# A change to a kernel

A Trainium2 kernel in raw Bass. Each change is traced through the code before it is run; then its result is given, and at the end why.

## The kernel

This version passes the check below. Parts that the changes do not touch are left out, as marked.

~~~python
from contextlib import ExitStack
import numpy as np
import concourse.bass as bass
from concourse import mybir
F32 = mybir.dt.float32
F32R = mybir.dt.float32r
BF16 = mybir.dt.bfloat16
I32 = mybir.dt.int32
ALU = mybir.AluOpType
ACT = mybir.ActivationFunctionType
AX = mybir.AxisListType
P = 128
B, T, C = 4, 256, 512
ROWS = B * T
NT = ROWS // P
KT = C // P
EPS = 1e-5
MASKED = -1e30
# ... lines 19 to 23 left out
NCL = 64
THRESHOLD = 0.01
TEMPERATURE = 0.1
MH, MP, MN, MG, MK = 128, 64, 128, 8, 4
PAIRS = MH // 2 // MG
NXT = MH * MP // P
GHEADS = MH // MG
BLK = 3 * P
# ... lines 32 to 46 left out
    pool.tensor_scalar(mv[:, t, 0:1], mv[:, t, 0:1], mv[:, t, 1:2], -1.0, ALU.mult, ALU.mult).then_inc(s["shift"], 1)
class Shared:
    pass
def build_layernorm(nc, sh, ctx, tag, bank0, n=NT, into=None, banks=2, xn=None):
    ln = Shared()
    ln.n = n
    ln.stats = ctx.enter_context(nc.sbuf_tensor(tag + "_stats", [P, NT, 6], F32))
    ln.mv = ctx.enter_context(nc.sbuf_tensor(tag + "_mv", [P, NT, 2], F32))
    ln.xn = xn
    if xn is None:
        ln.xn = ctx.enter_context(nc.sbuf_tensor(tag + "_xn", [P, 2, C], F32))
    ln.hi, ln.lo = into or [ctx.enter_context(nc.sbuf_tensor(tag + name, [P, KT, n * P], F32R))
                            for name in ("_xnT_hi", "_xnT_lo")]
    ln.bank0 = bank0
    ln.s = {k: sh.sem(f"{tag}_{k}") for k in ("stat", "veps", "rstd", "shift", "xn", "turned", "hi", "lo")}
    def stats_dve(dve, t):
        layernorm_stats(nc, dve, sh.x, t, ln.stats, ln.mv, ln.s, 0)
    def rstd_pool(pool, t):
        layernorm_rstd(pool, t, ln.mv, sh.mhalf, ln.s, 0)
    def normalize_act(act, t):
        act.wait_ge(ln.s["shift"], t + 1)
        at_least(act, ln.s["turned"], t - 1)
        act.activation(ln.xn[:, t % 2, :], sh.x[:, t, :], ACT.Identity, scale=ln.mv[:, t, 1:2],
                       bias=ln.mv[:, t, 0:1]).then_inc(ln.s["xn"], 1)
    def turn_pe(pe, t):
        pe.wait_ge(ln.s["xn"], t + 1)
        at_least(pe, ln.s["lo"], t + 1 - banks)
        for k in range(KT):
            last = pe.transpose(sh.ps[:, ln.bank0 + t % banks, k * P:(k + 1) * P],
                                ln.xn[:, t % 2, k * P:(k + 1) * P], sh.ident[:, :])
        last.then_inc(ln.s["turned"], 1)
    def place(t):
        return slice((t % ln.n) * P, (t % ln.n + 1) * P)
    def psum(t):
        return sh.ps[:, ln.bank0 + t % banks, :].rearrange("p (k c) -> p k c", k=KT)
    def hi_act(act, t):
        act.wait_ge(ln.s["turned"], t + 1)
        act.copy(ln.hi[:, :, place(t)], psum(t)).then_inc(ln.s["hi"], 1)
    def lo_dve(dve, t):
        dve.wait_ge(ln.s["hi"], t + 1)
        dve.tensor_tensor(ln.lo[:, :, place(t)], psum(t), ln.hi[:, :, place(t)].bitcast(F32),
                          ALU.subtract).then_inc(ln.s["lo"], 1)
    ln.stats_dve, ln.rstd_pool, ln.normalize_act = stats_dve, rstd_pool, normalize_act
    ln.turn_pe, ln.hi_act, ln.lo_dve, ln.place = turn_pe, hi_act, lo_dve, place
    return ln
def three_pass(pe, out, lhs, rhs, tiles=KT, fresh=True):
    for k in range(tiles):
        (lh, ll), (rh, rl) = lhs(k), rhs(k)
        pe.matmul(out, lh, rh, start=(fresh and k == 0), stop=False)
        pe.matmul(out, lh, rl, start=False, stop=False)
        last = pe.matmul(out, ll, rh, start=False, stop=(k == tiles - 1))
    return last
def build_attention(nc, sh, ins):
    with ExitStack() as ctx:
        def sb(name, shape, dt=F32):
            return ctx.enter_context(nc.sbuf_tensor("att_" + name, shape, dt))
        sem = lambda name: sh.sem("att_" + name)
        ps, x = sh.ps, sh.x
# ... lines 105 to 110 left out
        gate = sb("gate", [P, 1])
# ... lines 112 to 116 left out
        inner = ExitStack()
        def isb(name, shape, dt=F32):
            return inner.enter_context(nc.sbuf_tensor("att_" + name, shape, dt))
        with inner:
# ... lines 121 to 123 left out
            NRAW = 4
            wq_raw = isb("w_raw", [P, NRAW, C])
            wq_hi, wq_lo = isb("w_hi", [P, 3, KT, C], F32R), isb("w_lo", [P, 3, KT, C], F32R)
# ... lines 127 to 134 left out
            made, misc = sem("made"), sem("misc_in")
            pool_padded, dve_padded = sem("pool_padded"), sem("dve_padded")
            w_hi_done, w_lo_pool, w_lo_dve = sem("w_hi_done"), sem("w_lo_pool"), sem("w_lo_dve")
            pre_done = sem("pre_done")
            proj, roped, rope_added, v_done = sem("proj"), sem("roped"), sem("rope_added"), sem("v_done")
            turned, turn_out = sem("turned"), sem("turn_out")
# ... lines 141 to 158 left out
                def load_w(n):
                    c, k = chunks[n]
                    if n >= NRAW:
                        wait_lo(sp, n - NRAW + 1)
                    col = COLUMN[c] * C
                    sp.dma_start(wq_raw[:, n % NRAW, :], ins["w_attn_T"][k * P:(k + 1) * P, col:col + C])\
                      .then_inc(w_in[n % NRAW], 16)
# ... lines 166 to 475 left out
        w_raw = sb("wp_raw", [P, 2, C])
        w_hi, w_lo = sb("wp_hi", [P, KT, C], F32R), sb("wp_lo", [P, KT, C], F32R)
# ... lines 478 to 491 left out
        block = ctx.enter_context(nc.Block())
# ... lines 493 to 521 left out
        def _(sp):
            for k in range(KT):
                at_least(sp, wp_lo, k - 1)
                sp.dma_start(w_raw[:, k % 2, :], ins["w_proj_T"][k * P:(k + 1) * P, :]).then_inc(wp_in[k], 16)
        @block.gpsimd
        def _(pool):
            def split_w(k):
                pool.wait_ge(wp_in[k], 16)
                pool.tensor_copy(w_hi[:, k, :], w_raw[:, k % 2, :]).then_inc(wp_hi, 1)
                pool.wait_ge(wp_hi, k + 1)
                pool.tensor_tensor(w_lo[:, k, :], w_raw[:, k % 2, :], w_hi[:, k, :].bitcast(F32), ALU.subtract)\
                    .then_inc(wp_lo, 1)
# ... lines 534 to 700 left out
def ffn_parts(nc, sh, ctx, tag, m, ln, logit_banks, dense_banks):
    f = Shared()
# ... lines 703 to 709 stand in the diff
    LAST = 2 * SOFT + 2
# ... lines 711 to 714 left out
    def w_high(act, k):
        act.wait_ge(f.w_in, 16)
        act.copy(m.w_hi[:, k, :], m.w_raw[:, k, :]).then_inc(f.w_hi_done, 1)
    def w_low(engine, k):
# ... lines 719 to 733 stand in the diff
        three_pass(pe, bank, lambda k: (ln.hi[:, k, ln.place(t)], ln.lo[:, k, ln.place(t)]),
                   lambda k: (m.w_hi[:, k, :], m.w_lo[:, k, :]), fresh=False).then_inc(dense, 1)
    def turn_best(pe, h):
        pe.wait_ge(sm, SOFT * h + 6)
        pe.transpose(ps[0:NCL, ln.bank0, h * P:(h + 1) * P], m.best[:, h, :], sh.ident[:, :]).then_inc(best_T, 1)
    def spread_mask(pe):
        pe.wait_ge(sm, LAST)
        pe.matmul(ps[:, ln.bank0 + 1, :], m.chosen, sh.one_hot[:, :], start=True, stop=True).then_inc(mask_ps, 1)
    def exp_half(act, h):
        act.wait_ge(sm, SOFT * h + 2)
        act.activation(m.prob[:, half_of(h), :], m.prob[:, half_of(h), :], ACT.Exp, scale=1.0 / TEMPERATURE)\
           .then_inc(ex, 1)
    def wait_x(engine, t):
        engine.wait_ge(f.x_odd if t % 2 else f.x_even, t // 2 + 1)
    def add_part(engine, t):
        engine.wait_ge(dense_read, t + 1)
        engine.tensor_tensor(x[:, t, :], x[:, t, :], m.part[:, t % 4, :], ALU.add)\
# ... lines 751 to 757 stand in the diff
                          m.row[:, 0, rows].unsqueeze(2).broadcast_to([P, 4, NCL]), ALU.subtract).then_inc(sm, 1)
    def best_half(dve, h):
        rows, prob = half_of(h), m.prob[:, half_of(h), :]
        dve.wait_ge(ex, h + 1)
        dve.tensor_reduce(m.row[:, 1, rows], prob, AX.X, ALU.add).then_inc(sm, 1)
# ... lines 763 to 788 left out
    def rows_pool(pool):
# ... lines 790 to 814 stand in the diff
            ln.stats_dve(dve, t)
        for t in range(NT):
            if t + 3 < NT:
# ... lines 818 to 827 stand in the diff
        cluster_mask(dve)
# ... lines 829 to 832 left out
    def rows_act(act, between):
        ln.normalize_act(act, 0)
        for t in range(NT):
# ... lines 836 to 844 stand in the diff
    return f
def build_ffn(nc, sh, ins):
    with ExitStack() as ctx:
        def sb(name, shape, dt=F32):
            return ctx.enter_context(nc.sbuf_tensor("ffn1_" + name, shape, dt))
        sem = lambda name: sh.sem("ffn1_" + name)
        m = Shared()
        m.w_raw, m.w_hi, m.w_lo = sb("w_raw", [P, KT, C]), sb("w_hi", [P, KT, C], F32R), sb("w_lo", [P, KT, C], F32R)
        m.prob, m.row, m.best = sb("prob", [P, NT, NCL]), sb("row", [P, 4, NT]), sb("best", [P, 2, NCL])
        m.best_c, m.chosen = sb("best_c", [NCL, 1])[:, :], sb("chosen", [NCL, P], BF16)[:, :]
# ... lines 855 to 861 stand in the diff
        bias_in, bias_done = sem("bias_in"), sem("bias_done")
        ln = build_layernorm(nc, sh, ctx, "ffn1_ln", 6)
        f = ffn_parts(nc, sh, ctx, "ffn1", m, ln, (2, 1), (3, 4, 5, 0, 2))
# ... lines 865 to 876 stand in the diff
# ... lines 877 to 893 left out
            pool.affine_select(out=bias_low[:, :], in_=bias_low[:, :], compare_op=ALU.is_ge, fill=0.0,
                               base=-1, pattern=[[0, C]], channel_multiplier=1).then_inc(bias_done, 1)
            pool.wait_ge(bias_done, 6)
            pool.tensor_tensor(sh.bias_parts[:, :], bias[:, :], bias_low[:, :], ALU.add).then_inc(bias_done, 1)
            ln.rstd_pool(pool, 6)
            f.w_low(pool, 0)
            ln.rstd_pool(pool, 7)
# ... lines 901 to 907 stand in the diff
# ... lines 908 to 910 left out
        def _(act):
            def between(t):
                if t == 0:
                    act.wait_ge(c_in, 16)
                    act.copy(sh.c_hi[:, :, :], c_raw[:, :, :]).then_inc(c_done, 1)
                if 2 <= t < 2 + KT:
                    f.w_high(act, t - 2)
            f.rows_act(act, between)
        @block.vector
        def _(dve):
            f.rows_dve(dve, lambda t: None, lambda: None)
        @block.tensor
        def _(pe):
            def before_mask():
                pe.wait_ge(hot, 2)
            def before_logits():
                pe.wait_ge(c_done, 2)
            def before_dense():
                pe.wait_ge(bias_done, 7)
            f.rows_pe(pe, (), before_logits, before_dense, before_mask)
LEAD = 5
NEXT = [(kind, k) for k in range(1, PAIRS + 1) for kind in "xg"] + [("b", 0), ("c", 0)]
CONVS = [it for it in NEXT if it[0] != "g"]
RAW = 3
WCOLS = len(CONVS) * (MK + 1) + PAIRS
AUX = ([("out", 0, i) for i in range(2)] + [("cb", b) for b in range(B)] + [("out", 0, i) for i in (2, 3)]
# ... lines 937 to 942 stand in the diff
    order = [2 * NXT + 2 * MG, tile["b"](0, 0), tile["c"](0, 0), tile["x"](0, 0), tile["g"](0, 0)]
    for g in range(MG):
        for kind, k in NEXT:
# ... lines 946 to 949 left out
def build_mixer(nc, sh, ins, out):
    with ExitStack() as ctx:
        def sb(name, shape, dt=F32):
            return ctx.enter_context(nc.sbuf_tensor("mix_" + name, shape, dt))
        sem = lambda name: sh.sem("mix_" + name)
        ps, x = sh.ps, sh.x
        w_stream, wo_stream = ins["w_in_stream"], ins["w_out_T"]
        cum_rows = nc.dram_tensor("cum_rows", (MH, ROWS), F32, kind="Internal").ap()
        xnT_hi = sb("xnT_hi", [P, KT, ROWS], F32R)
        xnT_lo = sb("xnT_lo", [P, KT, ROWS], F32R)
        consts = sb("consts", [P, MG, WCOLS])
        lead_w = sb("lead_w", [P, 3 * (MK + 1)])
        norm_w = sb("norm_w", [P, MG, PAIRS])
        dt_rows = sb("dt_rows", [P, NT, MH])
        ncum_rows = sb("ncum_rows", [P, NT, MH])
        w_raw = sb("w_raw", [P, RAW, KT * P])
        w_split = sb("w_split", [P, 2, 2, KT, P], F32R)
# ... lines 967 to 1101 stand in the diff
        cur_norm = sb("cur_norm", [P, PAIRS])
# ... lines 1103 to 1105 left out
        spread = sb("spread", [P, 2, B, BLK])
        cb = sb("cb", [P, B, BLK])
        decay = sb("decay", [P, 2, B, BLK])
        xT = sb("xT", [P, 2, ROWS])
        x_dt = sb("x_dt", [P, NT, P])
        gated = sb("gated", [P, 2, ROWS])
        g_hi, g_lo = sb("g_hi", [P, 4, ROWS], F32R), sb("g_lo", [P, 4, ROWS], F32R)
        square = sb("square", [P, ROWS])
        squares = sb("squares", [P, ROWS])
# ... lines 1115 to 1120 left out
        spread_in = [sem(f"spread_in{a}") for a in range(2)]
        ones_made, cur_ready = sem("ones_made"), sem("cur_ready")
# ... lines 1123 to 1130 left out
        flat = lambda ap, letters: ap.rearrange(f"p {letters} -> p ({letters})")
        m = Shared()
        m.w_raw = flat(bcT[:, :, :], "a t").rearrange("p (k c) -> p k c", c=C)
        m.w_hi = flat(g_hi[:, 0:2, :], "s t").rearrange("p (k c) -> p k c", c=C)
        m.w_lo = flat(w_split[:, :, :, :, :], "h s k c").rearrange("p (k c) -> p k c", c=C)
        m.prob = flat(cb[:, :, :], "b c")[:, 0:NT * NCL].rearrange("p (t c) -> p t c", c=NCL)
# ... lines 1137 to 1146 stand in the diff
        def n_conv(g, item):
            return LEAD - 2 + len(CONVS) * g + CONVS.index(item)
# ... lines 1149 to 1177 left out
        def _(sp):
            def load_w(n, at):
                at_least(sp, w_lo_done, n - RAW)
                sp.dma_start(w_raw[:, at % RAW, :], w_stream[bass.ds(n, 1), :, :]).then_inc(w_arrived[at % RAW], 16)
# ... lines 1182 to 1185 left out
            def load_spread(g, k, a):
                head = GHEADS * g + 2 * k + a
# ... lines 1188 to 1194 stand in the diff
                    load_spread(g, 0, 0)
                    load_spread(g, 0, 1)
                w = ahead(last)
                for k in range(PAIRS):
# ... lines 1199 to 1210 left out
                    if more:
# ... lines 1212 to 1219 stand in the diff
                sp.dma_start(out[t * P:(t + 1) * P, :], x[:, t, :]).then_inc(stored, 16)
            sp.wait_ge(stored, 16 * NT)
        @block.gpsimd
        def _(pool):
            def split_w(n, at, uses):
                if not (isinstance(n, int) and n < 3):
                    pool.wait_ge(projected, 2 * (n - 2))
                pool.wait_ge(w_arrived[at % RAW], 16 * uses)
                raw = w_raw[:, at % RAW, :].rearrange("p (k c) -> p k c", c=P)
                one = ones1[:, 0:1].unsqueeze(2).broadcast_to([P, KT, P])
                pool.tensor_tensor(w_hi[:, at % 2, :, :], raw, one, ALU.mult).then_inc(w_hi_done, 1)
                pool.wait_ge(w_hi_done, n)
                pool.tensor_tensor(w_lo[:, at % 2, :, :], raw, w_hi[:, at % 2, :, :].bitcast(F32),
                                   ALU.subtract).then_inc(w_lo_done, 1)
            def raw_uses(at):
                return at // RAW + (1 if at % RAW else 0)
# ... lines 1236 to 1254 left out
            def add_square(g, k):
                if k:
                    pool.wait_ge(squared, PAIRS * g + k + 1)
                    pool.tensor_tensor(squares[:, :], squares[:, :], square[:, :], ALU.add).then_inc(summed, 1)
            def group_rstd(g, at):
                pool.wait_ge(aux_free, at)
                pool.tensor_tensor(rstd[:, :], rstd[:, :], sh.mhalf[:, 0:1].broadcast_to([P, NT]), ALU.pow)\
# ... lines 1262 to 1276 stand in the diff
                    mine = w[2 * k:2 * k + 2]
# ... lines 1278 to 1282 left out
                        add_square(g - 1, PAIRS - 1)
# ... lines 1284 to 1297 stand in the diff
                            f.w_low(pool, j)
                    gate_pair(g, k)
                    if more:
# ... lines 1301 to 1308 stand in the diff
            add_square(MG - 1, PAIRS - 1)
# ... lines 1310 to 1314 left out
        def _(act):
# ... lines 1316 to 1368 left out
            def body(g, first, last):
# ... lines 1370 to 1403 left out
                if not last:
                    for kind, dst in (("b", bT), ("c", cT)):
                        w, bias = cur_conv((kind, 0))
                        for half in range(2):
                            tap0(n_product(g, (kind, 0)), dst, w, bias, half, bank_of((kind, 0)))
# ... lines 1409 to 1419 stand in the diff
            over_groups(act, body)
# ... lines 1421 to 1425 left out
        def _(dve):
# ... lines 1427 to 1482 left out
            def body(g, first, last):
# ... lines 1484 to 1491 left out
                for k in range(PAIRS):
# ... lines 1493 to 1518 left out
                    for half in range(2):
                        dve.wait_ge(y_done, 2 * pair + half + 1)
                        cols = slice(half * 512, (half + 1) * 512)
                        dve.scalar_tensor_tensor(out=xT[:, k % 2, cols], in0=xT[:, k % 2, cols],
                                                 scalar=cur[:, d_col:d_col + 1], in1=ps[:, 4 + half, :],
                                                 op0=ALU.mult, op1=ALU.add).then_inc(y_skip, 1)
                if not last:
                    for kind, dst in (("b", bT), ("c", cT)):
                        for half in range(2):
# ... lines 1528 to 1536 stand in the diff
                take_out(TAIL, t, t, False)
# ... lines 1538 to 1548 left out
                dve.wait_ge(x_added, t + 1)
# ... lines 1550 to 1564 stand in the diff
                               lambda k: (w_hi[:, at % 2, k, :], w_lo[:, at % 2, k, :]),
                               lambda k: (xnT_hi[:, k, cols], xnT_lo[:, k, cols])).then_inc(projected, 1)
# ... lines 1567 to 1629 left out
            def body(g, first, last):
# ... lines 1631 to 1655 left out
                if not last:
# ... lines 1657 to 1664 stand in the diff
                if t == 4:
                    sum_squares(MG - 1, TAIL + 4)
# ... lines 1667 to 1673 stand in the diff
        sh.enter = ctx.enter_context
        sh.held = []
        def sem(name):
            sh.held.append(nc.alloc_semaphore(name=name))
            return sh.held[-1]
        sh.sem = sem
        sb = lambda name, shape, dt=F32: ctx.enter_context(nc.sbuf_tensor(name, shape, dt))
        sh.ps = ctx.enter_context(nc.psum_tensor("ps", [P, 8, 512], F32))
        sh.x = sb("x", [P, NT, C])
        sh.ident, sh.ident16 = sb("ident", [P, P]), sb("ident16", [P, P], BF16)
        sh.zeros = sb("zeros", [P, P], BF16)
        sh.mask_qk = sb("mask_qk", [P, P], BF16)
        sh.mhalf = sb("minus_half", [P, 1])
        sh.x_arrived = [sh.sem(f"x_arrived{t}") for t in range(NT)]
        def end_of_phase():
            nc.clear_and_free_semaphores(sh.held)
            sh.held = []
# ... lines 1691 to 1697 stand in the diff
        end_of_phase()
# ... lines 1699 to 1704 left out
    place = lambda a: np.ascontiguousarray(a.astype(np.float32).reshape(2, P, HD).transpose(1, 0, 2))
# ... lines 1706 to 1709 left out
    bias = a["L0_attn_b_conv_b"].reshape(-1, P)
# ... lines 1711 to 1715 left out
    consts = np.zeros((MG, P, WCOLS), np.float32)
# ... lines 1717 to 1749 left out
    ins, given = {}, {}
# ... lines 1751 to 1753 left out
        ins[name] = nc.dram_tensor("in_" + name, v.shape, mybir.dt.from_np(v.dtype), kind="ExternalInput").ap()
# ... lines 1755 to 1758 left out
~~~

## The check

Each version is built for the chip and then run in the instruction-level simulator with its race detector on. The run must end, and the outputs must be finite and agree with the reference within bounds. A version can fail by a data race, a semaphore race, a deadlock, NaN or inf, wrong values, a read of memory that it has not written, or a refusal by the build. The simulator fills memory that was never written with NaN and refuses most reads of bytes that still belong to an earlier tile. The race detector takes semaphore waits and drains, with what follows from them, as order. Queue order serves between TensorE's matmuls and transposes, except in the row-tile case below; on another engine it does not order a compute instruction's write after an earlier compute instruction's read, whatever the distance. It also counts as data races, when nothing orders them, two engines on one PSUM bank and 32-partition quadrant, reads included; two matmuls from different row tiles of one tiling mode into one bank and quadrant; and two Pool instructions in which different Q7 cores both read or both write the same 16 partitions, the cores being counted from each operand's start partition. A wait on an engine's compute instruction covers its earlier compute instructions. Most reads of SBUF or PSUM bytes last written under another tensor's name are refused, padding included.

## Change 1, to the kernel above

~~~diff
--- before.py
+++ after.py
@@ -703,7 +703,8 @@
     ps, x = sh.ps, sh.x
     sem = lambda name: sh.sem(f"{tag}_{name}")
     f.w_in, f.w_hi_done, f.w_lo_done = sem("w_in"), sem("w_hi_done"), sem("w_lo_done")
-    logits, sm, ex, best_T = sem("logits"), sem("softmax"), sem("exp"), sem("best_T")
+    logits, logits_out, turned = sem("logits"), sem("logits_out"), sem("logits_turned")
+    sm, ex, best_T = sem("softmax"), sem("exp"), sem("best_T")
     mask_ps, masked = sem("mask_ps"), sem("masked")
     dense, dense_read = sem("dense"), sem("dense_read")
     f.x_even, f.x_odd = sem("x_even"), sem("x_odd")
@@ -719,15 +720,26 @@
         engine.wait_ge(f.w_hi_done, k + 1)
         engine.tensor_tensor(m.w_lo[:, k, :], m.w_raw[:, k, :], m.w_hi[:, k, :].bitcast(F32), ALU.subtract)\
               .then_inc(f.w_lo_done, 1)
-    def row_logits(pe, t):
-        pe.wait_ge(ln.s["lo"], t + 1)
-        three_pass(pe, ps[:, logit_banks[t // 4], (t % 4) * NCL:(t % 4 + 1) * NCL],
-                   lambda k: (ln.hi[:, k, ln.place(t)], ln.lo[:, k, ln.place(t)]),
-                   lambda k: (sh.c_hi[:, k, :], sh.c_lo[:, k, :])).then_inc(logits, 1)
+    def half_logits(pe, h):
+        pe.wait_ge(ln.s["lo"], 4 * h + 4)
+        cols = slice(h * 512, (h + 1) * 512)
+        three_pass(pe, ps[:, logit_banks[h], :], lambda k: (sh.c_hi[:, k, :], sh.c_lo[:, k, :]),
+                   lambda k: (ln.hi[:, k, cols], ln.lo[:, k, cols])).then_inc(logits, 1)
+    def copy_logits(act, h):
+        act.wait_ge(logits, h + 1)
+        act.copy(m.logits_T[:, h * 512:(h + 1) * 512], ps[0:NCL, logit_banks[h], :]).then_inc(logits_out, 1)
+    def turn_logits(pe, h):
+        pe.wait_ge(logits_out, h + 1)
+        for j in range(4):
+            t = 4 * h + j
+            last = pe.transpose(ps[:, logit_banks[h], j * NCL:(j + 1) * NCL], m.logits_T[:, t * P:(t + 1) * P],
+                                sh.ident[0:NCL, 0:NCL])
+        last.then_inc(turned, 1)
     def dense_rows(pe, t, before_dense):
         if t == 0:
             pe.wait_ge(f.w_lo_done, KT)
             before_dense()
+        pe.wait_ge(ln.s["lo"], t + 1)
         at_least(pe, dense_read, t - len(dense_banks) + 1)
         bank = ps[:, dense_banks[t % len(dense_banks)], :]
         pe.matmul(bank, sh.two_ones[:, :], sh.bias_parts[:, :], start=True, stop=False)
@@ -751,7 +763,7 @@
               .then_inc(f.x_odd if t % 2 else f.x_even, 1)
     def centre_half(dve, h):
         rows = half_of(h)
-        dve.wait_ge(logits, 4 * h + 4)
+        dve.wait_ge(turned, h + 1)
         dve.tensor_reduce(m.row[:, 0, rows], logits_of(h), AX.X, ALU.max).then_inc(sm, 1)
         dve.wait_ge(sm, SOFT * h + 1)
         dve.tensor_tensor(m.prob[:, rows, :], logits_of(h),
@@ -790,25 +802,34 @@
         for t in range(0, NT, 2):
             add_part(pool, t)
     def rows_pe(pe, early, before_logits, before_dense, before_mask):
+        def dense(t):
+            if t < NT:
+                dense_rows(pe, t, before_dense)
+        done = 0
         ln.turn_pe(pe, 0)
-        for t in range(NT):
-            if t + 1 < NT:
-                ln.turn_pe(pe, t + 1)
-            if t == 0:
+        for t in range(1, NT):
+            ln.turn_pe(pe, t)
+            if t == 5:
                 before_logits()
-            row_logits(pe, t)
-            if t in early:
-                dense_rows(pe, early.index(t), before_dense)
-            if t == NT - 1:
-                turn_best(pe, 0)
-        n = len(early)
-        for t in range(n, NT):
-            dense_rows(pe, t, before_dense)
-            if t == n + 1:
-                turn_best(pe, 1)
-            if t == n + 2 - (n > 2):
-                before_mask()
-                spread_mask(pe)
+                half_logits(pe, 0)
+            elif t in early:
+                dense(done)
+                done += 1
+            if t == 6:
+                turn_logits(pe, 0)
+        half_logits(pe, 1)
+        dense(done)
+        turn_logits(pe, 1)
+        turn_best(pe, 0)
+        dense(done + 1)
+        dense(done + 2)
+        turn_best(pe, 1)
+        if done < 2:
+            dense(done + 3)
+        before_mask()
+        spread_mask(pe)
+        for t in range(done + 3 + (done < 2), NT):
+            dense(t)
     def rows_dve(dve, row_of_x, before_mask):
         for t in range(3):
             row_of_x(t)
@@ -818,10 +839,8 @@
                 row_of_x(t + 3)
                 ln.stats_dve(dve, t + 3)
             ln.lo_dve(dve, t)
-            if t == 5:
-                centre_half(dve, 0)
-            if t == 6:
-                best_half(dve, 0)
+        centre_half(dve, 0)
+        best_half(dve, 0)
         centre_half(dve, 1)
         best_half(dve, 1)
         before_mask()
@@ -836,9 +855,11 @@
             if t + 1 < NT:
                 ln.normalize_act(act, t + 1)
             ln.hi_act(act, t)
+            between(t)
             if t == 6:
-                exp_half(act, 0)
-            between(t)
+                copy_logits(act, 0)
+        exp_half(act, 0)
+        copy_logits(act, 1)
         exp_half(act, 1)
     f.w_high, f.w_low, f.wait_x = w_high, w_low, wait_x
     f.rows_pool, f.rows_pe, f.rows_dve, f.rows_act = rows_pool, rows_pe, rows_dve, rows_act
@@ -855,7 +876,8 @@
         m.mask, m.part = sb("mask", [P, C])[:, :], sb("part", [P, 4, C])
         bias, bias_low = sb("bias", [2, C]), sb("bias_low", [2, C])
         bias_high, two_ones = sb("bias_high", [2, C], F32R), sb("two_ones", [2, P])
-        c_raw = sb("c_raw", [P, KT, NCL])
+        c_raw = sb("c_raw", [P, KT, P])
+        m.logits_T = sb("logits_T", [NCL, ROWS])
         assigned, assigned_f = sb("assigned", [NCL, C], I32), sb("assigned_f", [NCL, C])
         cluster_id = sb("cluster_id", [NCL, 1])
         c_in, misc, made, c_done, hot = sem("c_in"), sem("misc_in"), sem("made"), sem("c_done"), sem("hot")
@@ -865,12 +887,14 @@
         block = ctx.enter_context(nc.Block())
         @block.sync
         def _(sp):
-            sp.dma_start(c_raw[:, :, :], ins["centroids_T"]).then_inc(c_in, 16)
+            sp.wait_ge(made, 1)
+            sp.dma_start(c_raw[:, :, 0:NCL], ins["centroids_T"]).then_inc(c_in, 16)
             sp.dma_start(bias[:, :], ins["ffn_bias"].partition_broadcast(2)).then_inc(bias_in, 16)
             sp.dma_start(m.w_raw[:, :, :], ins["w_ffn_T"].rearrange("(k p) n -> p k n", p=P)).then_inc(f.w_in, 16)
             sp.dma_start(assigned[:, :], ins["assignments"].partition_broadcast(NCL)).then_inc(misc, 16)
         @block.gpsimd
         def _(pool):
+            pool.memset(c_raw[:, :, :], 0.0).then_inc(made, 1)
             pool.iota(cluster_id[:, :], pattern=[[0, 1]], base=0, channel_multiplier=1,
                       allow_small_or_imprecise_dtypes=True).then_inc(made, 1)
             pool.memset(two_ones[:, :], 1.0).then_inc(bias_done, 1)
@@ -901,7 +925,7 @@
             for k in range(1, KT):
                 f.w_low(pool, k)
             pool.wait_ge(misc, 16)
-            pool.wait_ge(made, 1)
+            pool.wait_ge(made, 2)
             pool.tensor_copy(assigned_f[:, :], assigned[:, :]).then_inc(hot, 1)
             pool.wait_ge(hot, 1)
             pool.tensor_scalar(sh.one_hot[:, :], assigned_f[:, :], cluster_id[:, 0:1], None, ALU.is_equal)\
@@ -937,6 +961,10 @@
        + [("x", 0, h) for h in range(2)] + [("var", h) for h in range(2)]
        + [(kind, k, i) for k in range(1, PAIRS) for kind, n in (("out", 4), ("x", 2)) for i in range(n)])
 AUX_FIRST = [use for use in AUX if use[0] != "var" and (use[0] != "out" or use[1] > 1)]
+SOFTPLUS = ((0.5087390542030334, 0.44998228549957275, 0.29751530289649963),
+            (0.4228949546813965, -0.9652982354164124, 0.06819929927587509),
+            (0.46979019045829773, -0.6826319694519043, 0.5340136289596558),
+            (0.5707834959030151, -0.10904345661401749, 0.9881095290184021))
 def stream_order():
     tile = {"g": lambda g, k: g * PAIRS + k, "x": lambda g, k: NXT + g * PAIRS + k,
             "b": lambda g, k: 2 * NXT + g, "c": lambda g, k: 2 * NXT + MG + g}
@@ -967,135 +995,6 @@
         w_hi, w_lo = w_split[:, 0], w_split[:, 1]
         w_arrived, projected = [sem(f"w_arrived{n}") for n in range(RAW)], sem("projected")
         w_hi_done, w_lo_done = sem("w_hi_done"), sem("w_lo_done")
-        def lead_split(pool, n):
-            if n == 3:
-                pool.wait_ge(projected, 2)
-            pool.wait_ge(w_arrived[n % RAW], 16)
-            raw = w_raw[:, n % RAW, :].rearrange("p (k c) -> p k c", c=P)
-            pool.tensor_copy(w_hi[:, n % 2, :, :], raw).then_inc(w_hi_done, 1)
-            pool.wait_ge(w_hi_done, n)
-            pool.tensor_tensor(w_lo[:, n % 2, :, :], raw, w_hi[:, n % 2, :, :].bitcast(F32), ALU.subtract)\
-                .then_inc(w_lo_done, 1)
-        with ExitStack() as inner:
-            def isb(name, shape, dt=F32):
-                return inner.enter_context(nc.sbuf_tensor("mdt_" + name, shape, dt))
-            ln = build_layernorm(nc, sh, inner, "mln", 6, into=(xnT_hi, xnT_lo))
-            wd_raw, wd_hi, wd_lo = isb("dt_raw", [P, KT, P]), isb("dt_hi", [P, KT, P], F32R), isb("dt_lo", [P, KT, P], F32R)
-            head = isb("head", [MH, 3])
-            z, e, s1, w2, pl = (isb(n, [MH, ROWS]) for n in ("z", "e", "s1", "w2", "poly"))
-            dt, da, cum, ones = (isb(n, [MH, ROWS]) for n in ("dt", "da", "cum", "ones"))
-            made, w_in, c_in, w_done = sem("dt_made"), sem("dt_w_in"), sem("dt_c_in"), sem("dt_w_done")
-            proj, step, ex, moved = sem("dt_proj"), sem("dt_step"), sem("dt_exp"), sem("dt_moved")
-            turned = sem("dt_turned")
-            STEPS = 17
-            block = inner.enter_context(nc.Block())
-            @block.sync
-            def _(sp):
-                sp.dma_start(wd_raw[:, :, :].rearrange("p k c -> p (k c)"), w_stream[0, :, :]).then_inc(w_in, 16)
-                sp.dma_start(head[:, 0:1], ins["dt_bias"].unsqueeze(1)).then_inc(c_in, 16)
-                sp.dma_start(head[:, 1:2], ins["A_log"].unsqueeze(1)).then_inc(c_in, 16)
-                sp.dma_start(consts[:, :, :], ins["consts"]).then_inc(c_in, 16)
-                sp.dma_start(lead_w[:, :], ins["lead_w"]).then_inc(c_in, 16)
-                sp.dma_start(norm_w[:, :, :], ins["norm_w"]).then_inc(c_in, 16)
-                for n in range(1, RAW + 1):
-                    sp.dma_start(w_raw[:, n % RAW, :], w_stream[n, :, :]).then_inc(w_arrived[n % RAW], 16)
-                sp.wait_ge(c_in, 5 * 16)
-                sp.wait_ge(step, STEPS)
-                sp.dma_start(cum_rows, cum[:, :]).then_inc(moved, 16)
-                sp.wait_ge(moved, 16)
-            @block.gpsimd
-            def _(pool):
-                for t in range(4):
-                    ln.rstd_pool(pool, t)
-                pool.wait_ge(w_done, 1)
-                pool.tensor_tensor(wd_lo[:, :, :], wd_raw[:, :, :], wd_hi[:, :, :].bitcast(F32), ALU.subtract)\
-                    .then_inc(w_done, 1)
-                for t in range(4, NT):
-                    ln.rstd_pool(pool, t)
-                pool.memset(ones[:, :], 1.0).then_inc(made, 1)
-                for n in (1, 2, 3):
-                    lead_split(pool, n)
-            @block.scalar
-            def _(act):
-                ln.normalize_act(act, 0)
-                for t in range(NT):
-                    if t + 1 < NT:
-                        ln.normalize_act(act, t + 1)
-                    ln.hi_act(act, t)
-                    if t == 1:
-                        act.wait_ge(w_in, 16)
-                        act.copy(wd_hi[:, :, :], wd_raw[:, :, :]).then_inc(w_done, 1)
-                act.wait_ge(c_in, 5 * 16)
-                act.activation(head[:, 2:3], head[:, 1:2], ACT.Exp).then_inc(ex, 1)
-                for half in range(2):
-                    cols = slice(half * 512, (half + 1) * 512)
-                    act.wait_ge(proj, half + 1)
-                    act.activation(e[:, cols], ps[:, half, :], ACT.Abs, bias=head[:, 0:1]).then_inc(ex, 1)
-                    act.activation(z[:, cols], ps[:, half, :], ACT.Relu, bias=head[:, 0:1]).then_inc(ex, 1)
-                act.wait_ge(ex, 5)
-                act.activation(e[:, :], e[:, :], ACT.Exp, scale=-1.0).then_inc(ex, 1)
-            @block.vector
-            def _(dve):
-                for t in range(3):
-                    ln.stats_dve(dve, t)
-                for t in range(NT):
-                    if t + 3 < NT:
-                        ln.stats_dve(dve, t + 3)
-                    ln.lo_dve(dve, t)
-                nstep = [0]
-                def chained(instruction):
-                    nstep[0] += 1
-                    instruction.then_inc(step, 1)
-                    dve.wait_ge(step, nstep[0])
-                dve.wait_ge(ex, 6)
-                chained(dve.tensor_scalar(s1[:, :], e[:, :], 2.0, None, ALU.add))
-                chained(dve.reciprocal(s1[:, :], s1[:, :]))
-                chained(dve.tensor_tensor(s1[:, :], s1[:, :], e[:, :], ALU.mult))
-                chained(dve.tensor_tensor(w2[:, :], s1[:, :], s1[:, :], ALU.mult))
-                chained(dve.tensor_scalar(pl[:, :], w2[:, :], 1.0 / 13.0, None, ALU.mult))
-                for n in (11, 9, 7, 5, 3):
-                    chained(dve.scalar_tensor_tensor(out=pl[:, :], in0=pl[:, :], scalar=1.0 / n, in1=w2[:, :],
-                                                     op0=ALU.add, op1=ALU.mult))
-                chained(dve.scalar_tensor_tensor(out=pl[:, :], in0=pl[:, :], scalar=1.0, in1=s1[:, :], op0=ALU.add,
-                                                 op1=ALU.mult))
-                chained(dve.scalar_tensor_tensor(out=dt[:, :], in0=pl[:, :], scalar=2.0, in1=z[:, :], op0=ALU.mult,
-                                                 op1=ALU.add))
-                chained(dve.tensor_scalar(da[:, :], dt[:, :], head[:, 2:3], -1.0, ALU.mult, ALU.mult))
-                dve.wait_ge(made, 1)
-                for b in range(B):
-                    tb = slice(b * T, (b + 1) * T)
-                    chained(dve.tensor_tensor_scan(cum[:, tb], ones[:, tb], da[:, tb], 0.0, ALU.mult, ALU.add))
-                for n in range(4):
-                    dve.wait_ge(turned, n + 1)
-                    dst, scale = ((dt_rows, 1.0), (ncum_rows, -1.0))[n // 2]
-                    dve.tensor_scalar(dst[:, 4 * (n % 2):4 * (n % 2) + 4, :],
-                                      ps[:, 4 + n, :].rearrange("p (t h) -> p t h", h=MH), scale, None, ALU.mult)
-            @block.tensor
-            def _(pe):
-                for t in range(NT):
-                    ln.turn_pe(pe, t)
-                pe.wait_ge(w_done, 2)
-                for half in range(2):
-                    pe.wait_ge(ln.s["lo"], 4 * half + 4)
-                    cols = slice(half * 512, (half + 1) * 512)
-                    three_pass(pe, ps[:, half, :], lambda k: (wd_hi[:, k, :], wd_lo[:, k, :]),
-                               lambda k: (xnT_hi[:, k, cols], xnT_lo[:, k, cols])).then_inc(proj, 1)
-                pe.wait_ge(ex, 5)
-                for n in (1, 2):
-                    pe.wait_ge(w_lo_done, n)
-                    for half in range(2):
-                        cols = slice(half * 512, (half + 1) * 512)
-                        three_pass(pe, ps[:, 2 * n - 2 + half, :],
-                                   lambda k: (w_hi[:, n % 2, k, :], w_lo[:, n % 2, k, :]),
-                                   lambda k: (xnT_hi[:, k, cols], xnT_lo[:, k, cols])).then_inc(projected, 1)
-                for n in range(4):
-                    pe.wait_ge(step, STEPS)
-                    src = (dt, cum)[n // 2]
-                    for j in range(4):
-                        t = 4 * (n % 2) + j
-                        last = pe.transpose(ps[:, 4 + n, j * P:(j + 1) * P], src[:, t * P:(t + 1) * P],
-                                            sh.ident[:, :])
-                    last.then_inc(turned, 1)
         wo_raw = sb("wo_raw", [P, 2, C])
         wo_hi, wo_lo = sb("wo_hi", [P, 4, C], F32R), sb("wo_lo", [P, 4, C], F32R)
         cur = sb("cur", [P, WCOLS])
@@ -1137,10 +1036,28 @@
         m.row, m.best = sb("ffn_row", [P, 4, NT]), sb("ffn_best", [P, 2, NCL])
         m.best_c, m.chosen = sb("ffn_best_c", [NCL, 1])[:, :], sb("ffn_chosen", [NCL, P], BF16)[:, :]
         m.mask = xT[:, 0, 0:C]
+        m.logits_T = xT[0:NCL, 1, :]
         m.part = flat(gated[:, :, :], "s t").rearrange("p (s c) -> p s c", c=C)
         ln = build_layernorm(nc, sh, ctx, "ffn2_ln", 0, into=(xnT_hi, xnT_lo),
                              xn=square[:, :].rearrange("p (s c) -> p s c", c=C))
         f = ffn_parts(nc, sh, ctx, "ffn2", m, ln, (2, 3), (4, 5, 6, 7, 2))
+        flat = lambda ap, letters: ap.rearrange(f"p {letters} -> p ({letters})")
+        wide = lambda ap, letters, n: flat(ap, letters)[:, n * ROWS:(n + 1) * ROWS]
+        mln = build_layernorm(nc, sh, ctx, "mln", 6, into=(xnT_hi, xnT_lo),
+                              xn=square[:, :].rearrange("p (s c) -> p s c", c=C))
+        dt_raw = x_dt[:, 0:KT, :]
+        dt_hi = g_hi[:, 0, 0:KT * P].rearrange("p (k c) -> p k c", c=P)
+        dt_lo = g_lo[:, 0, 0:KT * P].rearrange("p (k c) -> p k c", c=P)
+        head, shifts = sb("head", [MH, 3]), sb("shifts", [MH, 4])
+        z, e, poly, dt = (wide(u[:, :, :], "t c", n) for n in range(4))
+        e2, factor, da = (wide(decay[:, :, :, :], "a b c", n) for n in range(3))
+        cum, ones = squares, wide(spread[:, :, :, :], "a b c", 0)
+        dt_in, c_in, dt_split = sem("dt_in"), sem("c_in"), sem("dt_split")
+        shifts_made, rate_done, dt_proj = sem("shifts_made"), sem("rate_done"), sem("dt_proj")
+        dt_abs, dt_exp, dt_factor, dt_sum = sem("dt_abs"), sem("dt_exp"), sem("dt_factor"), sem("dt_sum")
+        dt_step, cum_stored, dt_turned, dt_out = sem("dt_step"), sem("cum_stored"), sem("dt_turned"), sem("dt_out")
+        DT_READY, CUM_READY = 5, 8
+        DT_BANKS = (6, 7, 4, 5)
         block = ctx.enter_context(nc.Block())
         def n_product(g, item):
             return LEAD + len(NEXT) * g + NEXT.index(item)
@@ -1188,7 +1105,6 @@
                 at_least(sp, exped, head - 1)
                 row = cum_rows[bass.ds(head, 1), :].broadcast_to([P, ROWS]).rearrange("p (b t) -> p b t", t=T)
                 sp.dma_start(spread[:, a, :, 0:T], row).then_inc(spread_in[a], 16)
-                sp.dma_start(spread[:, a, :, T:BLK], row[:, :, P:T]).then_inc(spread_in[a], 16)
             def body(g, first, last):
                 if first:
                     load_wo(g, 0)
@@ -1212,8 +1128,24 @@
                         load_spread(g, k + 1, 1)
                 for dg, j in w[2 * PAIRS:]:
                     load_w(LEAD + len(NEXT) * (g + dg) + j, LEAD + j)
-            for n in range(RAW + 1, LEAD + 2):
-                load_w(n, n)
+            def store_cum(half):
+                cols = slice(half * 512, (half + 1) * 512)
+                sp.wait_ge(dt_step, CUM_READY * (half + 1))
+                sp.dma_start(cum_rows[:, cols], cum[:, cols]).then_inc(cum_stored, 16)
+            sp.dma_start(flat(dt_raw, "k c"), w_stream[0, :, :]).then_inc(dt_in, 16)
+            sp.dma_start(head[:, 0:1], ins["dt_bias"].unsqueeze(1)).then_inc(c_in, 16)
+            sp.dma_start(head[:, 1:2], ins["A_log"].unsqueeze(1)).then_inc(c_in, 16)
+            sp.dma_start(lead_w[:, :], ins["lead_w"]).then_inc(c_in, 16)
+            for n in range(1, RAW + 1):
+                sp.dma_start(w_raw[:, n % RAW, :], w_stream[n, :, :]).then_inc(w_arrived[n % RAW], 16)
+            sp.dma_start(consts[:, :, :], ins["consts"]).then_inc(c_in, 16)
+            sp.dma_start(norm_w[:, :, :], ins["norm_w"]).then_inc(c_in, 16)
+            load_w(RAW + 1, RAW + 1)
+            load_w(RAW + 2, RAW + 2)
+            store_cum(0)
+            load_w(RAW + 3, RAW + 3)
+            store_cum(1)
+            sp.wait_ge(cum_stored, 32)
             over_groups(sp, body)
             for t in range(NT):
                 f.wait_x(sp, t)
@@ -1262,15 +1194,15 @@
                     .then_inc(rstd_done, 1)
             def causal(g, k, a):
                 for b in range(B):
-                    diag = spread[:, a, b, :].rearrange("p (i c) -> p i c", c=P)[:, 0::2, :]
-                    last = pool.affine_select(out=diag, in_=diag, compare_op=ALU.is_ge, fill=MASKED, base=0,
-                                              pattern=[[0, 2], [1, P]], channel_multiplier=-1)
+                    blocks = spread[:, a, b, :].rearrange("p (i c) -> p i c", c=P)
+                    last = pool.affine_select(out=blocks[:, 0::2, :], in_=blocks[:, 0:2, :], compare_op=ALU.is_ge,
+                                              fill=MASKED, base=0, pattern=[[0, 2], [1, P]], channel_multiplier=-1)
                 last.then_inc(selected, 1)
             def body(g, first, last):
                 w = ahead(last)
                 if first:
                     for a in range(2):
-                        pool.wait_ge(spread_in[a], 32)
+                        pool.wait_ge(spread_in[a], 16)
                         causal(g, 0, a)
                 for k in range(PAIRS):
                     more = not (last and k == PAIRS - 1)
@@ -1284,14 +1216,14 @@
                     if k == 1 and not first:
                         group_rstd(g - 1, n_aux(g, ("var", 1)) + 1)
                     if more:
-                        pool.wait_ge(spread_in[0], 32 * (PAIRS * g + k + 2))
+                        pool.wait_ge(spread_in[0], 16 * (PAIRS * g + k + 2))
                     wo_low(g, k)
                     if more:
                         causal(g, k + 1, 0)
                     for dg, j in mine[1:]:
                         split_ahead(g, dg, j)
                     if more:
-                        pool.wait_ge(spread_in[1], 32 * (PAIRS * g + k + 2))
+                        pool.wait_ge(spread_in[1], 16 * (PAIRS * g + k + 2))
                     else:
                         pool.wait_ge(projected, 2 * (N_PRODUCTS - 1))
                         for j in range(KT):
@@ -1301,8 +1233,27 @@
                         causal(g, k + 1, 1)
                 for dg, j in w[2 * PAIRS:]:
                     split_ahead(g, dg, j)
+            def add_linear(half):
+                cols = slice(half * 512, (half + 1) * 512)
+                pool.wait_ge(dt_exp, half + 1)
+                pool.tensor_tensor(z[:, cols], z[:, cols], e[:, cols], ALU.add).then_inc(dt_sum, 1)
             pool.memset(ones1[:, :], 1.0).then_inc(ones_made, 1)
-            pool.wait_ge(ones_made, 1)
+            for n, (_, shift, _) in enumerate(SOFTPLUS):
+                pool.memset(shifts[:, n:n + 1], shift).then_inc(shifts_made, 1)
+            pool.memset(ones[:, 0:T], 1.0).then_inc(ones_made, 1)
+            for t in range(3):
+                mln.rstd_pool(pool, t)
+            pool.wait_ge(dt_split, 1)
+            pool.tensor_tensor(dt_lo, dt_raw, dt_hi.bitcast(F32), ALU.subtract).then_inc(dt_split, 1)
+            mln.rstd_pool(pool, 3)
+            pool.wait_ge(ones_made, 2)
+            split_w(1, 1, raw_uses(1))
+            for t in range(4, NT):
+                mln.rstd_pool(pool, t)
+            split_w(2, 2, raw_uses(2))
+            add_linear(0)
+            split_w(3, 3, raw_uses(3))
+            add_linear(1)
             for n in range(4, LEAD + 2):
                 split_w(n, n, raw_uses(n))
             over_groups(pool, body)
@@ -1409,11 +1360,52 @@
                     for kind, dst in (("b", bT), ("c", cT)):
                         silu_conv(n_conv(g, (kind, 0)), dst[:, :])
                     load_exp()
-            act.wait_ge(ones_made, 1)
+            def dt_exponential(half):
+                cols = slice(half * 512, (half + 1) * 512)
+                act.wait_ge(dt_proj, half + 1)
+                act.activation(e[:, cols], ps[:, 4 + half, :], ACT.Abs, bias=head[:, 0:1]).then_inc(dt_abs, 1)
+                act.activation(z[:, cols], ps[:, 4 + half, :], ACT.Relu, bias=head[:, 0:1]).then_inc(dt_abs, 1)
+                act.wait_ge(dt_abs, 2 * half + 2)
+                act.activation(e[:, cols], e[:, cols], ACT.Exp, scale=-1.0).then_inc(dt_exp, 1)
+                act.wait_ge(dt_exp, half + 1)
+                act.activation(e2[:, cols], e[:, cols], ACT.Square).then_inc(dt_factor, 1)
+            def dt_factors(half):
+                cols = slice(half * 512, (half + 1) * 512)
+                for n, (scale, _, _) in enumerate(SOFTPLUS):
+                    used = 4 * half + n
+                    if used >= 2:
+                        act.wait_ge(dt_step, CUM_READY * ((used - 2) // 4) + (used - 2) % 4 + 1)
+                    act.activation(factor[:, (n % 2) * 512:(n % 2 + 1) * 512], e[:, cols], ACT.Square, scale=scale,
+                                   bias=shifts[:, n:n + 1]).then_inc(dt_factor, 1)
+            def dt_to_rows(n):
+                half, which = n // 2, n % 2
+                act.wait_ge(dt_turned, n + 1)
+                dst, scale = ((dt_rows, 1.0), (ncum_rows, -1.0))[which]
+                act.activation(dst[:, 4 * half:4 * half + 4, :],
+                               ps[:, DT_BANKS[n], :].rearrange("p (t h) -> p t h", h=MH), ACT.Identity,
+                               scale=scale).then_inc(dt_out, 1)
+            mln.normalize_act(act, 0)
+            act.wait_ge(dt_in, 16)
+            act.copy(dt_hi, dt_raw).then_inc(dt_split, 1)
+            for t in range(NT):
+                if t + 1 < NT:
+                    mln.normalize_act(act, t + 1)
+                if t == 7:
+                    dt_exponential(0)
+                mln.hi_act(act, t)
+                if t == 2:
+                    act.wait_ge(c_in, 5 * 16)
+                    act.activation(head[:, 2:3], head[:, 1:2], ACT.Exp).then_inc(rate_done, 1)
+            act.wait_ge(shifts_made, 4)
+            dt_factors(0)
+            dt_exponential(1)
+            dt_factors(1)
             for n, dst in ((1, bT), (2, cT), (3, xT[:, 0, :])):
                 for half in range(2):
                     tap0(n, dst, lead_w[:, (n - 1) * MK + MK - 1:(n - 1) * MK + MK],
                          lead_w[:, 3 * MK + n - 1:3 * MK + n], half, 2 if n == 2 else 0)
+            for n in range(4):
+                dt_to_rows(n)
             for n, dst in ((1, bT[:, :]), (2, cT[:, :]), (3, xT[:, 0, :])):
                 silu_conv(n - 1, dst)
             silu_gate(4, gated[:, 0, :])
@@ -1528,9 +1520,42 @@
                             conv_taps(n_conv(g, (kind, 0)), dst, cur_w((kind, 0)), half, bank_of((kind, 0)))
                         if kind == "b":
                             scale_x(n_aux(g, ("x", PAIRS - 1, 0)), GHEADS * g + GHEADS)
+            def dt_and_sums(half):
+                cols = slice(half * 512, (half + 1) * 512)
+                base, done = CUM_READY * half, 5 * half
+                dve.wait_ge(dt_factor, done + 1)
+                for n, (_, _, rest) in enumerate(SOFTPLUS):
+                    dve.wait_ge(dt_factor, done + n + 2)
+                    if n:
+                        dve.wait_ge(dt_step, base + n)
+                    dve.scalar_tensor_tensor(out=poly[:, cols], in0=factor[:, (n % 2) * 512:(n % 2 + 1) * 512],
+                                             scalar=rest, in1=poly[:, cols] if n else e2[:, cols],
+                                             op0=ALU.add, op1=ALU.mult).then_inc(dt_step, 1)
+                dve.wait_ge(dt_step, base + 4)
+                dve.wait_ge(dt_sum, half + 1)
+                dve.scalar_tensor_tensor(out=dt[:, cols], in0=poly[:, cols], scalar=-1.0, in1=z[:, cols],
+                                         op0=ALU.mult, op1=ALU.add).then_inc(dt_step, 1)
+                dve.wait_ge(dt_step, base + DT_READY)
+                dve.wait_ge(rate_done, 1)
+                dve.tensor_scalar(da[:, cols], dt[:, cols], head[:, 2:3], -1.0, ALU.mult, ALU.mult).then_inc(dt_step, 1)
+                dve.wait_ge(dt_step, base + 6)
+                dve.wait_ge(ones_made, 2)
+                for b in (2 * half, 2 * half + 1):
+                    tb = slice(b * T, (b + 1) * T)
+                    dve.tensor_tensor_scan(cum[:, tb], ones[:, 0:T], da[:, tb], 0.0, ALU.mult, ALU.add)\
+                       .then_inc(dt_step, 1)
+            for t in range(3):
+                mln.stats_dve(dve, t)
+            for t in range(NT):
+                if t + 3 < NT:
+                    mln.stats_dve(dve, t + 3)
+                mln.lo_dve(dve, t)
+            for half in range(2):
+                dt_and_sums(half)
             for n, dst in ((1, bT), (2, cT), (3, xT[:, 0, :])):
                 for half in range(2):
                     conv_taps(n - 1, dst, lead_w[:, (n - 1) * MK:n * MK], half, 2 if n == 2 else 0)
+            dve.wait_ge(dt_out, 4)
             scale_x(0, 0)
             over_groups(dve, body)
             for t in range(4):
@@ -1550,15 +1575,19 @@
             f.rows_dve(dve, row_of_x, lambda: None)
         @block.tensor
         def _(pe):
-            readers = [("conv", 0), ("conv", 1)]
-            def product(n, at, reader):
+            readers = [None, None]
+            def product(n, at, reader, halves=(0, 1)):
                 pe.wait_ge(w_lo_done, n)
-                kind, count = readers.pop(0)
-                readers.append(reader)
-                for half in range(2):
+                if 0 in halves:
+                    readers.append(reader)
+                before = readers[-3]
+                if 1 in halves:
+                    readers.pop(0)
+                kind, count = before or ("none", 0)
+                for half in halves:
                     if kind == "conv":
                         pe.wait_ge(convolved, 6 * count + 3 * half + 3)
-                    else:
+                    if kind == "gate":
                         pe.wait_ge(silu_g, 2 * count + half + 1)
                     cols = slice(half * 512, (half + 1) * 512)
                     three_pass(pe, ps[:, 2 * ((at + 1) % 2) + half, :],
@@ -1657,8 +1686,36 @@
                     next_product(g, ("b", 0))
                     turn_x(n_aux(g, ("x", PAIRS - 1, 0)), n_conv(g, ("x", PAIRS)), 0)
                     next_product(g, ("c", 0))
+            def dt_product(half):
+                pe.wait_ge(dt_split, 2)
+                pe.wait_ge(mln.s["lo"], 4 * half + 4)
+                cols = slice(half * 512, (half + 1) * 512)
+                three_pass(pe, ps[:, 4 + half, :], lambda k: (dt_hi[:, k, :], dt_lo[:, k, :]),
+                           lambda k: (xnT_hi[:, k, cols], xnT_lo[:, k, cols])).then_inc(dt_proj, 1)
+            def turn_dt(n):
+                half, which = n // 2, n % 2
+                pe.wait_ge(dt_step, CUM_READY * half + (DT_READY, CUM_READY)[which])
+                src = (dt, cum)[which]
+                for j in range(4):
+                    t = 4 * half + j
+                    last = pe.transpose(ps[:, DT_BANKS[n], j * P:(j + 1) * P], src[:, t * P:(t + 1) * P],
+                                        sh.ident[:, :])
+                last.then_inc(dt_turned, 1)
+            for t in range(5):
+                mln.turn_pe(pe, t)
+            dt_product(0)
+            mln.turn_pe(pe, 5)
+            mln.turn_pe(pe, 6)
+            product(1, 1, ("conv", 0), (0,))
+            mln.turn_pe(pe, 7)
+            dt_product(1)
+            product(1, 1, ("conv", 0), (1,))
+            product(2, 2, ("conv", 1))
             product(3, 3, ("conv", 2))
+            for n in range(4):
+                turn_dt(n)
             product(4, 4, ("gate", 0))
+            pe.wait_ge(dt_out, 4)
             turn_x(0, 2, 0)
             over_groups(pe, body)
             for t in range(NT):
@@ -1667,7 +1724,7 @@
                 out_rows(TAIL + t + 2 * (t // 4), PAIRS * MG, 2, t, t % 4 == 0)
             pe.wait_ge(silu_g, 2 * PAIRS * MG)
             pe.wait_ge(y_skip, 2 * PAIRS * MG)
-            f.rows_pe(pe, (2, 4, 6), lambda: None, lambda: None, lambda: None)
+            f.rows_pe(pe, (2, 4), lambda: None, lambda: None, lambda: None)
 def build(nc, ins, out):
     with ExitStack() as ctx:
         sh = Shared()
@@ -1691,7 +1748,7 @@
             nc.all_engine_barrier()
         build_attention(nc, sh, ins)
         end_of_phase()
-        sh.c_hi, sh.c_lo = sb("c_hi", [P, KT, NCL], F32R), sb("c_lo", [P, KT, NCL], F32R)
+        sh.c_hi, sh.c_lo = sb("c_hi", [P, KT, P], F32R), sb("c_lo", [P, KT, P], F32R)
         sh.one_hot = sb("one_hot", [NCL, C], BF16)
         sh.bias_parts, sh.two_ones = sb("bias_parts", [2, C], F32R), sb("two_ones", [2, P], F32R)
         build_ffn(nc, sh, ins)
~~~

### Trace

1. Hunks in order.
- FFN parts: semaphores `logits_out` and `turned` are added. `row_logits` becomes `half_logits`, `copy_logits` and `turn_logits`, on `logit_banks` and `m.logits_T`.
- `centre_half` waits on `turned`. `rows_pe`, `rows_dve` and `rows_act` are reordered.
- FFN1: `c_raw` becomes [P,KT,P] with a memset, and `made` goes to 2.
- Mixer: the inner dt block is removed and rebuilt inside the main block on borrowed buffers (`x_dt`, `g_hi`, `g_lo`, `u`, `decay`, `squares`, `spread`), PSUM banks 4 to 7 and new semaphores.
- `spread` gets one DMA per head instead of two; `causal` fills block 2.
- `product` gains `halves`; `early` becomes (2, 4); `c_hi` and `c_lo` widen to P.

2. Half logits, shapes. Stationary `sh.c_hi[:, k, :]` is [128,128] and moving `ln.hi[:, k, cols]` is [128,512], so the output is one whole bank. `copy_logits` takes partitions 0 to 63. `turn_logits` transposes [64,128] with a 64×64 identity to [128,64] at `j * NCL`, which is the old layout. Are columns 64 to 127 of `c_raw` written? `pool.memset(c_raw[:, :, :], 0.0).then_inc(made, 1)` precedes the DMA, which follows `sp.wait_ge(made, 1)`; ACT reads after `c_in`. The iota raises `made` to 2, and the later wait is 2. Closed.

3. FFN order, deadlock question.
- PE at t=5 issues `turn_pe(5)` and `half_logits(0)`, needing lo 4.
- At t=6 it issues `turn_pe(6)`, then waits `logits_out` 1.
- ACT at t=6 issues normalize 7 (`turned` 6), hi 6 (`turned` 7, already issued), then `copy_logits(0)`. No cycle.
- Next, `half_logits(1)` needs lo 8, and DVE reaches lo 8 before `centre_half(0)`.
- `turn_logits(1)` waits `logits_out` 2, which follows `exp_half(0)`, which needs sm 2, which needs `turned` 1.
- `turn_best(0)` needs sm 6, and `best_half(0)` follows ex 1.

All of it advances.

4. Does a dense row overwrite a logit bank still being read? `dense_banks[4]` is bank 2, the half-0 logit bank, and `at_least(dense_read, 0)` gives no wait at t=4. In FFN2 `done` is 2, so `dense(done + 2)` is row 4, after `turn_best(0)` with sm 6, past `centre_half(0)`'s reads. In FFN1 row 4 comes later still. Row coverage is 0,1,2 | 3,4 | 5..7 in FFN2, and 0 | 1,2 | 3 | 4..7 in FFN1. Every row occurs once. `turn_best` uses `ln.bank0` after lo 8.

5. FFN2's `m.logits_T = xT[0:NCL, 1, :]`. Its earlier users feed `gated`, then the output rows, then x, and the layer norm reads x. ACT's copy depends on that layer norm, so the old accesses are behind it.

6. Softplus. At e=0 the factors are 0.2025+0.2975=0.5, 0.9318+0.0682=1, 0.4660+0.5340=1 and 0.0119+0.9881=1, product 0.5. At e=1 they are 1.2167, 0.3624, 0.5793 and 1.2013, product 0.3068; 1 − ln 2 is 0.3069. `dt = z + e − poly` therefore gives the softplus.

7. dt counters. `dt_factor` per half: one e2 Square plus four factors, so 1..5 and 6..10; DVE waits `done + 1` and `done + n + 2`. `dt_step` per half: four poly, dt, da and two scans, 8 in all. Factor slot reuse: used=2 waits 1, used=4 waits 3, used=6 waits 9, used=7 waits 10, each the reader of the same slot. `e` and `z` are guarded by `dt_abs`, `dt_exp` and `dt_sum`. `c_in` has five DMAs and one wait for 80.

8. Mixer start, deadlock. PE runs turns 0..4, `dt_product(0)`, turns 5 and 6, half 0 of product 1, turn 7. Pool does `split_w(1)` before rstd 4..7 and needs only `w_arrived[1]` and `ones_made` 2, both early. `split_w(3)` needs projected 2, after the second half of product 1, which needs `w_lo_done` 1 and lo 8. SP's `load_w(5)` needs `w_lo_done` 2, `store_cum(0)` needs step 8, and `load_w(6)` needs `w_lo_done` 3. ACT's tap for n=3 needs product 3, which needs `convolved` from n=1. No cycle appears.

9. `readers`: after product 1 half 0 the list is [None, None, conv0], so `readers[-3]` is None; half 1 sees the same and pops. Product 2 sees None. Product 3 sees conv0 and product 4 sees conv1. Two products back, as the two bank pairs demand.

10. PSUM. Transposes of dt use banks 6, 7, 4, 5. PE holds lo 8 from `dt_product(1)` before writing 6 and 7. Bank 4 was read by ACT for half 0, covered by `dt_step` 13; bank 5 is covered by 16. Afterwards `pe.wait_ge(dt_out, 4)` precedes `turn_x`, and product 4 uses banks 2 and 3 only.

11. Borrowed SBUF. `ones[:, 0:T]` lies in `spread`; the spread DMA comes after `cum_stored` 32, behind step 16. `decay` is rewritten by the exponentials, which depend on `spread`. `dt_raw` in `x_dt` is finished long before `scale_x`, which follows `dve.wait_ge(dt_out, 4)`. The shape of `u` is not printed; four widths need 4096 columns, and this cannot be settled.

12. `causal`: out blocks 0 and 2, in blocks 0 and 1. Block 1 holds row[P:T], the data the removed DMA gave block 2, and it stays unmasked. The counts 16 and 16·(…) match one DMA per load. The DMA waits on `exped`, so Pool's write to block 2 follows the old read.

13. Removed barrier. The old inner block ended before `dt_rows` and `ncum_rows` were used. Now ACT writes them, with DVE and PE waiting on `dt_out`. Who reads `ncum_rows`? If ACT itself, or Pool, a semaphore path is needed: `projected` 8 does not include `dt_out`. The group bodies are left out, so no unordered read is shown. ACT's dropped wait on `ones_made` is covered by `shifts_made` 4, a later Pool instruction.

14. Space: FFN1 gains about 7 KiB; the mixer gains about 2 KiB of persistent centroids and a few hundred bytes. Totals cannot be formed.

15. Weighing: no printed line yields a fault. The riskiest new access is the reuse of `spread` for `ones`, closed by `sp.wait_ge(cum_stored, 32)`. The remaining doubts are the readers of `ncum_rows` and the width of `u`, both outside the printed lines. The forecast is a pass.

Verdict before the run: it passes the check (chance of passing: 66 in 100).

### Result

The version passed the check.

## Why change 1 passed

A near version failed with a data race:

~~~text
PsumBankConflict: PSUM bank conflict (core 0): PE WRITE(ps) and the earlier DVE READ(ps) both use PSUM bank 2, partitions 0-31, and nothing orders them: the earlier instruction is DVE instruction #1689 and engine PE is only synchronized with DVE instructions through #1688.
Prior Instruction I-9129 : DVE TensorReduce wait:S[ffn2_logits_turned]>=1 out=[dt.float32@mix_ffn_row_set:[[32, 128], [1, 4]]] in=[dt.float32@ps_set+1024:[[4096, 128], [64, 4], [1, 64]]] op=AluOpType.max axis=AxisListType.X  update:S[ffn2_softmax]++1
[cut]
~~~

From that version to this one:

~~~diff
--- before.py
+++ after.py
@@ -1725,5 +1725,5 @@
             pe.wait_ge(silu_g, 2 * PAIRS * MG)
             pe.wait_ge(y_skip, 2 * PAIRS * MG)
-            f.rows_pe(pe, (1, 2, 3, 6), lambda: None, lambda: None, lambda: None)
+            f.rows_pe(pe, (2, 4), lambda: None, lambda: None, lambda: None)
 def build(nc, ins, out):
     with ExitStack() as ctx:
~~~

The tightest place is PSUM bank 2 in the second FFN. `ffn_parts(nc, sh, ctx, "ffn2", m, ln, (2, 3), (4, 5, 6, 7, 2))` makes it both the half-0 logit bank and the bank of dense row 4. For that row `at_least(pe, dense_read, t - len(dense_banks) + 1)` asks for 0.

With `(2, 4)`, `done` is 2, so row 4 is `dense(done + 2)`, issued after `turn_best(pe, 0)`. Its `pe.wait_ge(sm, SOFT * h + 6)` asks for 6. The two bank reads in `centre_half(0)` raise `sm` to 1 and 2, so both have finished.

With `(1, 2, 3, 6)`, rows 0 to 3 go early and `done` is 4. Row 4 is then `dense(done)`, right after `half_logits(1)` and before any wait on `sm`. The last DVE instruction known to PE is then the eighth `lo`, very likely #1688. #1689 is the max reduce at `ps_set+1024`, which is 2 × 512, bank 2. The blamed PE write is likely row 4's first matmul, `start=True`; the message is cut before it could name that instruction.

The deciding rule, in the message and in the Trainium skill's PSUM page, is that two engines on one bank and quadrant need an order.

On a chip. No chip run of this version is shown, and a pass in the simulator leaves that open.

The trace in hindsight. The forecast was right. Step 4 decided it: it asked whether row 4 overwrites bank 2 while it is being read, and closed that with `done` equal to 2 and `sm` 6. The recount agrees on `logits_out`, the slot waits 1, 3, 9 and 10, `dt_step` 13 and 16, the `readers` list, and the softplus products 0.5 and 0.3068.

Step 15 ranked the reuse of `spread` above bank 2, the place where the near version broke. Step 4 took `at_least` with 0 as no wait although its definition is left out; the message agrees. Step 5 rests on left-out readers of `xT`, and step 6 infers the whole fit from two end points.

The pass settles, for the simulator, the width of `u`, the readers of `ncum_rows` and the space.

To carry over. When a list of early rows moves where a row that lands in a reused PSUM bank is issued, recount for each value of the list where that is and whether TensorE has, before it, a wait covering the other engine's last read of the bank.
